# A change to a kernel

A Trainium2 kernel in raw Bass. Each change is traced through the code before it is run; then its result is given, and at the end why.

## The inputs

From the reference program:

~~~python
kernel_name = 'mk_flamingo_gated_d1_seqx_r4_fb8cf6'
~~~

The reference program's inputs, by name, type and shape:

~~~text
x: float32 [16, 256, 512]
ctx_2048: float32 [16, 256, 512]
g_xattn: float32 [1]
g_ffn: float32 [1]
L0_xattn_ssm_kernel: float32 [32, 512]
L0_xattn_D: float32 [32]
L0_ffn_conv_w: float32 [512, 2]
L0_ffn_Wq: float32 [512, 256]
L0_ffn_Wk: float32 [512, 256]
L0_ffn_Wv: float32 [512, 512]
L0_ffn_Wg: float32 [512, 512]
L0_ffn_router_w: float32 [16, 32, 2]
L0_ffn_Wout: float32 [512, 512]
~~~

## The kernel

This version passes the check below. Parts that the changes do not touch are left out, as marked.

~~~python
from contextlib import ExitStack
import numpy as np
import concourse.bass as bass
from concourse import mybir
ALU = mybir.AluOpType
ACT = mybir.ActivationFunctionType
F32 = mybir.dt.float32
F32R = mybir.dt.float32r
AX_X = mybir.AxisListType.X
P = 128
EPS = 1e-5
C_ID, C_MASK, C_RANK, C_COS, C_SIN, C_COLS = 0, 128, 256, 384, 400, 416
def view(ap, dims):
    return bass.AP(tensor=ap.tensor, offset=ap.offset, ap=[ap.ap[0]] + dims)
def can_wait(value):
    return not isinstance(value, int) or value > 0
def flamingo_gated_layer(nc, x, ctx_t, g_xattn, g_ffn, ssm_kernel, ssm_D, conv_w, Wq, Wk, Wv, Wg,
                         router_w, Wout, consts, out):
    NB, ROWS, L = x.shape
    HD = NB // 2
    NH = ROWS // HD
    CH = L // P
    RH, HDV, RATIO = router_w.shape
    DK = Wq.shape[1]
    HDK = DK // RH
    DV = Wv.shape[1]
    NROT = HD // 2
    PAIRS = RH // 2
    FULL = NROT * HD * NB
    HALF = HD // 2 * NB
    EXT = (HD + NROT) * NB
    ROW = HD * NB
    K0, LOG0 = DK, 2 * DK
    V0 = LOG0 + RH
    G0 = V0 + DV
    PROJ = G0 + DV
    xg = x.rearrange("b (h j) l -> h j b l", j=HD)
    og = out.rearrange("b (h j) l -> h j b l", j=HD)
    taps_dram = nc.dram_tensor("taps_dram", (NH, 2, P + L), F32, kind="Internal")
    with ExitStack() as stack:
        def sb(name, *free):
            return stack.enter_context(nc.sbuf_tensor(name, [P, *free], F32))
        def parts(name, *free):
            return [stack.enter_context(nc.sbuf_tensor(f"{name}_{k}", [P, *free], F32R)) for k in ("high", "low")]
        def setup_sb(name, *free):
            return setup.enter_context(nc.sbuf_tensor(name, [P, *free], F32))
        def sem(name):
            return stack.enter_context(nc.semaphore(name))
        const = sb("const", C_COLS)
        w_all_p = parts("w_all", CH, PROJ)
# ... lines 51 to 68 left out
        kv_pair = stack.enter_context(nc.sbuf_tensor("kv_pair", [P, 2, 2, CH, FULL + HALF], F32R))
        kv_p = [kv_pair[:, k, :, :, :] for k in range(2)]
        y_last = sb("y_last", CH, HALF)
        toep = stack.enter_context(nc.sbuf_tensor("toep", [P, 2, 2, L], F32R))
        z_terms = sb("z_terms", CH, 8 * ROW)
        x2 = sb("x2", 4, L)
        stats2 = sb("stats2", 6)
# ... lines 76 to 78 left out
        nmu2 = sb("nmu2", 1)
        nmr2 = sb("nmr2", 1)
        z = sb("z", L)
        ad = sb("ad", RH)
        u = sb("u", RH)
        sel = sb("sel", 2, RH, RATIO)
        th = sb("th", RH)
        th1 = sb("th1", RH)
        rth1 = sb("rth1", RH)
        ratio = sb("ratio", RH)
        eps_w = sb("eps_w", RH)
        o_var = sb("o_var", RH)
        o_ve = sb("o_ve", RH)
        o_rstd = sb("o_rstd", RH)
        setup = ExitStack()
        w_all = setup_sb("w_all", CH, PROJ)
        w_out = setup_sb("w_out", CH, L)
        w_tmp = z_terms[:, :, 0:DV]
        router = setup_sb("router", RH * HDV, RATIO)
        router_d = setup_sb("router_d", RH * HDV)
        taps = setup_sb("taps", P + L)
        taps_p = setup.enter_context(nc.sbuf_tensor("taps_p", [P, 2, P + L], F32R))
        setup.close()
        y_raw = sb("y_raw", CH, P)
        qk_sb = sb("qk_sb", 2 * RH, HDK)
        rot_a = sb("rot_a", 2 * RH, HDK)
        rot_b = sb("rot_b", 2 * RH, HDK)
        v_sb = sb("v_sb", DV)
        gate_sb = sb("gate_sb", DV)
        qke = sb("qke", 2 * RH, RATIO * HDK)
        qeT = sb("qeT", CH, P)
        keT = sb("keT", CH, P)
        att = sb("att", CH, CH, P)
        o_sq = sb("o_sq", RH, HDV)
        oT = sb("oT", CH, P)
        gated = sb("gated", DV)
        out_sb = sb("out_sb", 2, L)
        yT_p = parts("yT", CH, P)
        gatedT_p = parts("gatedT", CH, P)
        bank = [stack.enter_context(nc.psum_tensor(f"bank{i}", [P, 512], F32)) for i in range(8)]
        ident = const[:, C_ID:C_ID + P]
        mask = const[:, C_MASK:C_MASK + P]
        rank = const[:, C_RANK:C_RANK + P]
        s_taps_in, s_taps_out, s_consts, s_gates, s_wv, s_weights, s_wout = (
            sem(n) for n in ("s_taps_in", "s_taps_out", "s_consts", "s_gates", "s_wv", "s_weights", "s_wout"))
        s_x = [sem(f"s_x{i}") for i in range(2)]
        s_kx = [sem(f"s_kx{i}") for i in range(2)]
        s_toep = [sem(f"s_toep{i}") for i in range(2)]
        s_stored = [sem(f"s_stored{i}") for i in range(2)]
        taps_zero, taps_high, taps_ready, gates_ready, wout_ready = (
            sem("taps_zero"), sem("taps_high"), sem("taps_ready"), sem("gates_ready"), sem("wout_ready"))
        w_step, w_centred, w_high, w_ready, half_ready = (
            sem("w_step"), sem("w_centred"), sem("w_high"), sem("w_ready"), sem("half_ready"))
        conv_last_ps, last_copied, last_added = sem("conv_last_ps"), sem("last_copied"), sem("last_added")
        gatedT_ps, zT_ps, out_ps, logit_ps, q_ps, v_ps, g_ps, cnt_ps = (
            sem(n) for n in ("gatedT_ps", "zT_ps", "out_ps", "logit_ps", "q_ps", "v_ps", "g_ps", "cnt_ps"))
        conv_ps = [sem(f"conv_ps{i}") for i in range(CH)]
        qeT_ps, keT_ps, qT_ps, xo_ps, oT_ps, o_ps = (
            sem(n) for n in ("qeT_ps", "keT_ps", "qT_ps", "xo_ps", "oT_ps", "o_ps"))
        attn_ps = [sem(f"attn_ps{i}") for i in range(CH)]
        gatedT_high, y_cur, y_ready, th_ready, qk_copied, v_copied, gate_ready = (
            sem(n) for n in ("gatedT_high", "y_cur", "y_ready", "th_ready", "qk_copied", "v_copied", "gate_ready"))
        qeT_sb, keT_sb, qx_ready, oT_sb, o_squared = (
            sem(n) for n in ("qeT_sb", "keT_sb", "qx_ready", "oT_sb", "o_squared"))
        y_high = sem("y_high")
        kv_high = [sem(f"kv_high{i}") for i in range(CH)]
        kv_made = [sem(f"kv_made{i}") for i in range(CH)]
        rot_prod, rot_ready, rstd1_ready, rstd2_ready, o_rstd_ready = (
            sem(n) for n in ("rot_prod", "rot_ready", "rstd1_ready", "rstd2_ready", "o_rstd_ready"))
        kv_ready = [sem(f"kv_ready{i}") for i in range(CH)]
        mul_done = [sem(f"mul_done{i}") for i in range(CH)]
        mask_done = [sem(f"mask_done{i}") for i in range(CH)]
        y_low, gatedT_ready = sem("y_low"), sem("gatedT_ready")
        sum_done = [sem(f"sum_done{i}") for i in range(CH)]
# ... lines 153 to 159 left out
        FIRST, LAST = -2, NH
        def run(eng, step):
            def peeled(h):
                step(h // 2, h % 2, h % 4, 0 <= h - 1, 0 <= h < NH, 0 <= h + 1 < NH, h + 2 < NH)
            for h in range(FIRST, LAST + 1):
                peeled(h)
        SCORE_BANKS = (2, 4, 5, 3)
        PASSES = ((0, 0), (0, 1), (1, 0))
        block = stack.enter_context(nc.Block())
        @block.sync
        def _(eng):
            eng.dma_start(taps[0:NH, P:P + L], ssm_kernel).then_inc(s_taps_in, 16)
            eng.dma_start(d_tap[0:NH, :], ssm_D.rearrange("(h a) -> h a", a=1)).then_inc(s_taps_in, 16)
            eng.dma_start(kx[:, 0, :, :], ctx_t[0]).then_inc(s_kx[0], 16)
# ... lines 174 to 176 left out
            eng.wait_ge(taps_ready, 2)
            eng.dma_start(taps_dram.ap(), taps_p[0:NH, :, :].bitcast(F32)).then_inc(s_taps_out, 16)
            eng.wait_ge(s_taps_out, 16)
            def toeplitz(p, h):
                src = taps_dram.ap()[h, 0, :]
                src = bass.AP(tensor=src.tensor, offset=src.offset + 1, ap=[[1, P], [P + L, 2], [1, L]])
                eng.dma_start(toep[:, p, :, :].bitcast(F32), src).then_inc(s_toep[p], 16)
            def step(t, p, q, tail, back, front, pre):
                h = 2 * t + p
                if pre:
                    if not (isinstance(h, int) and h < -1):
                        if can_wait(h + 1):
                            eng.wait_ge(x2_ready, h + 1)
# ... lines 190 to 195 left out
                    if can_wait(h + 2):
                        eng.wait_ge(kv_made[CH - 1], h + 2)
                    eng.dma_start(kx[:, 1 - p, :, :], ctx_t[h + 3]).then_inc(s_kx[1 - p], 16)
                if tail:
                    eng.wait_ge(out_ready, h)
                    eng.dma_start(og[h - 1], out_sb[:, 1 - p, :]).then_inc(s_stored[1 - p], 16)
            run(eng, step)
            for p in range(2):
                eng.wait_ge(s_stored[p], 16 * (NH // 2))
        @block.tensor
        def _(eng):
            def transpose4(dst, src, last):
                for c in range(CH):
                    ins = nc.tensor.transpose(dst[:, c * P:(c + 1) * P], src(c), ident)
                ins.then_inc(last, 1)
            def add_transposed(h1):
                for c in range(CH):
                    eng.wait_ge(sum_done[max(c, 1)], h1 + 1)
                    for i in range(NROT):
                        ins = nc.tensor.matmul(bank[2][:, c * P:(c + 1) * P], z_terms[:, c, i * ROW:(i + 1) * ROW], ident,
                                               is_transpose=True, start=(c == 0 and i == 0), stop=(i == NROT - 1),
                                               skip_group_check=True)
                ins.then_inc(xo_ps, 1)
            def conv(p, lc, h1):
                for mc in range(lc + 1):
                    if lc == mc:
                        eng.wait_ge(kv_ready[mc], h1 + 1)
                    for i, (a, b) in enumerate(PASSES):
                        ins = nc.tensor.matmul(bank[lc % 2][:, :], toep[:, 1 - p, a, (lc - mc) * P:(lc - mc + 1) * P],
                                               kv_p[b][:, 1 - p, mc, 0:FULL],
                                               start=(mc == 0 and i == 0), stop=(mc == lc and i == len(PASSES) - 1))
                        if mc == lc and i == len(PASSES) - 1:
                            ins.then_inc(conv_ps[lc], 1)
            def conv_last(p, h1):
                eng.wait_ge(kv_ready[CH - 1], h1 + 1)
                both = bank[2][:, :].rearrange("p (k n) -> p k n", k=2)
                for diag in range(CH):
                    taps_block = slice(diag * P, (diag + 1) * P)
                    nc.tensor.matmul(both[:, :, diag * HALF:CH * HALF], toep[:, 1 - p, 0, taps_block],
                                     kv_pair[:, :, 1 - p, 0:CH - diag, FULL:FULL + HALF],
                                     start=(diag == 0), stop=False, skip_group_check=True)
                    ins = nc.tensor.matmul(both[:, 0, diag * HALF:CH * HALF], toep[:, 1 - p, 1, taps_block],
                                           kv_pair[:, 0, 1 - p, 0:CH - diag, FULL:FULL + HALF],
                                           start=False, stop=(diag == CH - 1), skip_group_check=True)
                ins.then_inc(conv_last_ps, 1)
            def project(dst, src_p, w_p, c0, cols, done, low_ready, value, passes=range(len(PASSES))):
                for i in passes:
                    a, b = PASSES[i]
                    if a == 1:
                        eng.wait_ge(low_ready, value)
                    for c in range(CH):
                        ins = nc.tensor.matmul(dst[:, 0:cols], src_p[a][:, c, :], w_p[b][:, c, c0:c0 + cols],
                                               start=(i == 0 and c == 0), stop=(i == len(PASSES) - 1 and c == CH - 1))
                        if i == len(PASSES) - 1 and c == CH - 1:
                            ins.then_inc(done, 1)
            eng.wait_ge(s_consts, 16)
            def step(t, p, q, tail, back, front, pre):
                h = 2 * t + p
                def attention_output():
                    for r in range(CH):
                        eng.wait_ge(mask_done[r], h)
                    eng.wait_ge(v_copied, h)
                    for c in range(CH):
                        for r in range(CH):
                            i = CH * c + r
                            ins = nc.tensor.matmul(bank[4][r * HDV:(r + 1) * HDV, c * P:(c + 1) * P],
                                                   v_sb[:, i * HDV:(i + 1) * HDV], att[:, r, c, :], start=True, stop=True)
                    ins.then_inc(oT_ps, 1)
                def scores():
                    eng.wait_ge(qeT_sb, h + 1)
# ... lines 266 to 270 left out
                    for c in range(CH):
                        for r in range(CH):
# ... lines 273 to 275 left out
                            if c == CH - 1:
                                ins.then_inc(attn_ps[r], 1)
                if back:
                    eng.wait_ge(z_ready, h + 1)
# ... lines 280 to 282 left out
                if front:
                    eng.wait_ge(s_toep[1 - p], 16 * (t + p + 1))
                    if can_wait(h + 1):
                        eng.wait_ge(mul_done[2], h + 1)
                    conv(p, 0, h + 1)
                    if can_wait(h + 1):
                        eng.wait_ge(mul_done[3], h + 1)
                    conv(p, 1, h + 1)
                if tail:
                    attention_output()
                if front:
                    eng.wait_ge(mul_done[0], h + 2)
                    conv(p, 2, h + 1)
                if tail:
# ... lines 297 to 304 left out
                if back:
                    if isinstance(h, int) and h == 0:
                        eng.wait_ge(w_ready, CH)
                    eng.wait_ge(y_high, h + 1)
                    if can_wait(h):
                        eng.wait_ge(mask_done[3], h)
                    project(bank[3], yT_p, w_all_p, 0, DK, q_ps, y_low, h + 1, passes=(0, 1))
                    if can_wait(h - 1):
                        eng.wait_ge(out_ready, h - 1)
                    project(bank[6], yT_p, w_all_p, K0, DK + RH, logit_ps, y_low, h + 1, passes=(0, 1))
                    project(bank[3], yT_p, w_all_p, 0, DK, q_ps, y_low, h + 1, passes=(2,))
                    project(bank[6], yT_p, w_all_p, K0, DK + RH, logit_ps, y_low, h + 1, passes=(2,))
                if front:
                    eng.wait_ge(mul_done[1], h + 2)
                    conv(p, 3, h + 1)
                if back:
                    eng.wait_ge(u_ready, h + 1)
                    eng.wait_ge(qk_copied, h + 1)
                    nc.tensor.matmul(bank[6][:, 0:RH], rank, u[:, :], start=True, stop=True).then_inc(cnt_ps, 1)
                if pre:
                    eng.wait_ge(qn_ready, h + 3)
                    if front:
                        eng.wait_ge(mul_last, h + 2)
                    transpose4(bank[2], lambda c: qn[:, c * P:(c + 1) * P], qT_ps)
                if back:
                    if can_wait(h):
                        eng.wait_ge(o_normed, h)
                    project(bank[4], yT_p, w_all_p, V0, DV, v_ps, y_low, h + 1)
                if tail:
                    eng.wait_ge(gated_ready, h)
                    if back:
                        eng.wait_ge(y_conv, h + 1)
                    else:
                        eng.wait_ge(keT_sb, h)
                    transpose4(bank[7], lambda c: gated[:, c * P:(c + 1) * P], gatedT_ps)
                if front:
                    if pre:
                        eng.wait_ge(qx_ready, h + 3)
                    add_transposed(h + 1)
                if back:
                    if can_wait(h):
                        eng.wait_ge(mask_done[2], h)
                    project(bank[5], yT_p, w_all_p, G0, DV, g_ps, y_low, h + 1)
                    eng.wait_ge(qke_ready, h + 1)
                    transpose4(bank[3], lambda c: qke[:, 4 * c:4 * c + 4, :], qeT_ps)
                    if tail:
                        eng.wait_ge(gatedT_ready, h)
                    transpose4(bank[7], lambda c: qke[:, RH + 4 * c:RH + 4 * c + 4, :], keT_ps)
                if tail:
                    if isinstance(h, int) and h == 1:
                        eng.wait_ge(w_ready, CH + 1)
                    eng.wait_ge(gatedT_high, h)
                    if back:
                        eng.wait_ge(ratio_ready, h + 1)
                    else:
                        eng.wait_ge(out_ready, h - 1)
                    project(bank[6], gatedT_p, w_out_p, 0, L, out_ps, gatedT_ready, h)
                if back:
                    scores()
            run(eng, step)
        @block.scalar
        def _(eng):
# ... lines 367 to 374 left out
            def weights_high(c):
                if c == 0:
                    eng.wait_ge(s_weights, 48)
                    eng.wait_ge(w_centred, 1)
                eng.activation(w_all_p[0][:, c, :], w_all[:, c, :], ACT.Copy).then_inc(w_high, 1)
            def output_weights_high():
                eng.wait_ge(s_wout, 16)
                eng.wait_ge(gates_ready, 1)
                eng.activation(w_out[:, :, :], w_out[:, :, :], ACT.Copy, scale=gates[:, 1:2]).then_inc(wout_ready, 1)
                eng.wait_ge(wout_ready, 1)
                eng.activation(w_out_p[0][:, :, :], w_out[:, :, :], ACT.Copy).then_inc(w_high, 1)
            def extend(dst, src, done):
                psum = src[:, :].rearrange("p (c n) -> p c n", c=CH)
                eng.activation(dst[:, :, 0:ROW], psum, ACT.Copy)
                eng.activation(dst[:, :, ROW:EXT], psum[:, :, 0:EXT - ROW], ACT.Copy).then_inc(done, 1)
            eng.wait_ge(taps_zero, 2)
            eng.activation(taps_p[0:NH, 0, :], taps[0:NH, :], ACT.Copy).then_inc(taps_high, 1)
            def kv_round(p, c, h2):
                eng.wait_ge(kv_made[c], h2 + 1)
                if can_wait(h2 - 1):
                    eng.wait_ge(conv_ps[CH - 1], h2 - 1)
                    eng.wait_ge(conv_last_ps, h2 - 1)
                eng.activation(kv_p[0][:, p, c, :], kv[:, c % 2, :], ACT.Copy).then_inc(kv_high[c], 1)
            def step(t, p, q, tail, back, front, pre):
# ... lines 399 to 403 left out
                if back:
# ... lines 405 to 409 left out
                    for c in range(CH):
                        ins = eng.activation(y_raw[:, c, :], bank[7][:, c * P:(c + 1) * P], ACT.Copy,
                                             scale=w_conv[:, c, 1:2])
                    ins.then_inc(y_cur, 1)
                if pre:
                    kv_round(p, 0, h + 2)
# ... lines 416 to 429 left out
                if back:
                    eng.wait_ge(y_conv, h + 1)
                    if can_wait(h):
                        eng.wait_ge(g_ps, h)
                    eng.activation(yT_p[0][:, :, :], y_raw[:, :, :], ACT.Silu).then_inc(y_high, 1)
                    eng.wait_ge(y_high, h + 1)
                    eng.activation(y_raw[:, :, :], y_raw[:, :, :], ACT.Silu).then_inc(y_ready, 1)
                if tail:
                    eng.wait_ge(o_ps, h)
# ... lines 439 to 457 left out
                if back:
# ... lines 459 to 472 left out
                    eng.activation(th1[:, :], th[:, :], ACT.Copy, bias=1.0).then_inc(th1_ready, 1)
                if pre:
                    eng.wait_ge(rstd1_ready, h + 3)
                    eng.activation(nmr1[:, :], nmu1[:, :], ACT.Copy, scale=rstd1[:, 0:1]).then_inc(nmr1_ready, 1)
# ... lines 477 to 482 left out
                    if can_wait(h + 1):
                        eng.wait_ge(mul_last, h + 1)
                        eng.wait_ge(mul_done[CH - 1], h + 1)
                    extend(qx[:, p, :, :], bank[2], qx_ready)
                if back:
                    eng.wait_ge(v_ps, h + 1)
                    if can_wait(h):
                        eng.wait_ge(oT_ps, h)
                    eng.activation(v_sb[:, :], bank[4][:, :], ACT.Copy).then_inc(v_copied, 1)
                if tail:
                    eng.wait_ge(gatedT_ps, h)
                    if can_wait(h - 1):
                        eng.wait_ge(out_ps, h - 1)
                    eng.activation(gatedT_p[0][:, :, :], bank[7][:, :].rearrange("p (c n) -> p c n", c=CH), ACT.Copy
                                   ).then_inc(gatedT_high, 1)
                if pre:
                    kv_round(p, 2, h + 2)
                    kv_round(p, 3, h + 2)
                if back:
                    eng.wait_ge(g_ps, h + 1)
                    if can_wait(h):
                        eng.wait_ge(gated_ready, h)
                    eng.activation(gate_sb[:, :], bank[5][:, :], ACT.Silu).then_inc(gate_ready, 1)
                if back:
                    eng.wait_ge(qeT_ps, h + 1)
                    if can_wait(h):
                        for r in range(CH):
                            eng.wait_ge(attn_ps[r], h)
                    eng.activation(qeT[:, :, :], bank[3][:, :].rearrange("p (c n) -> p c n", c=CH), ACT.Copy
                                   ).then_inc(qeT_sb, 1)
                    eng.wait_ge(keT_ps, h + 1)
                    eng.activation(keT[:, :, :], bank[7][:, :].rearrange("p (c n) -> p c n", c=CH), ACT.Copy
                                   ).then_inc(keT_sb, 1)
                if front:
                    eng.wait_ge(rstd2_ready, h + 2)
                    eng.activation(nmr2[:, :], nmu2[:, :], ACT.Copy, scale=rstd2[:, 0:1]).then_inc(nmr2_ready, 1)
                    if can_wait(h + 1):
                        eng.wait_ge(zT_ps, h + 1)
                    eng.wait_ge(nmr2_ready, h + 2)
                    eng.activation(z[:, :], x2[:, (q + 1) % 4, :], ACT.Identity, scale=rstd2[:, 0:1], bias=nmr2[:, 0:1]
                                   ).then_inc(z_ready, 1)
            run(eng, step)
        @block.gpsimd
        def _(eng):
            eng.memset(minus_half[:, :], -0.5).then_inc(half_ready, 1)
            eng.wait_ge(half_ready, 1)
            eng.wait_ge(s_consts, 16)
            def products(t, p, c, h2):
                if c == 0:
                    eng.wait_ge(s_kx[p], 16 * (t + 2))
                if c >= 2:
                    eng.wait_ge(kv_ready[c - 2], h2 + 1)
                elif can_wait(h2):
                    eng.wait_ge(kv_ready[c + 2], h2)
                eng.tensor_tensor(view(kv[:, c % 2, 0:FULL], [[ROW, NROT], [1, ROW]]),
                                  view(kx[:, p, c, 0:ROW], [[0, NROT], [1, ROW]]),
                                  view(kx[:, p, c, 0:ROW], [[NB, NROT], [1, ROW]]), ALU.mult)
                eng.tensor_tensor(kv[:, c % 2, FULL:FULL + HALF], kx[:, p, c, 0:HALF],
                                  kx[:, p, c, HALF:2 * HALF], ALU.mult).then_inc(kv_made[c], 1)
            def kv_rest(p, c, h2):
                eng.wait_ge(kv_high[c], h2 + 1)
                eng.tensor_tensor(kv_p[1][:, p, c, :], kv[:, c % 2, :], kv_p[0][:, p, c, :].bitcast(F32), ALU.subtract
                                  ).then_inc(kv_ready[c], 1)
            def rsqrt(dst, src, n, ready, value, done):
                eng.wait_ge(ready, value)
                eng.tensor_tensor(dst[:, 0:n], src[:, 0:n], minus_half[:, 0:n], ALU.pow).then_inc(done, 1)
            def step(t, p, q, tail, back, front, pre):
                h = 2 * t + p
                if pre:
# ... lines 552 to 559 left out
                if back:
# ... lines 561 to 566 left out
                    for a in range(2):
                        s = const[:, C_SIN + a * hf:C_SIN + a * hf + 1]
                        eng.tensor_tensor(rot_b[:, :, a * hf:(a + 1) * hf], qk_sb[:, :, (1 - a) * hf:(2 - a) * hf],
                                          view(s, [[0, 2 * RH], [1, hf]]), ALU.mult).then_inc(rot_prod, 1)
                    eng.wait_ge(rot_prod, 3 * h + 3)
                    eng.tensor_tensor(rot_a[:, :, :], rot_a[:, :, :], rot_b[:, :, :], ALU.add).then_inc(rot_ready, 1)
                if pre:
                    products(t, p, 2, h + 2)
# ... lines 575 to 582 left out
        def _(eng):
            eng.memset(taps[0:NH, 0:P], 0.0).then_inc(taps_zero, 1)
            eng.wait_ge(s_taps_in, 32)
            eng.tensor_tensor(taps[0:NH, P:P + 1], taps[0:NH, P:P + 1], d_tap[0:NH, :], ALU.add).then_inc(taps_zero, 1)
            eng.memset(u[:, :], 0.0).then_inc(taps_ready, 1)
            eng.wait_ge(taps_high, 1)
            eng.tensor_tensor(taps_p[0:NH, 1, :], taps[0:NH, :], taps_p[0:NH, 0, :].bitcast(F32), ALU.subtract
                              ).then_inc(taps_ready, 1)
            def prepare_weights():
                wv = w_all[:, :, V0:V0 + DV]
                eng.wait_ge(s_wv, 32)
                eng.tensor_tensor(router_d[:, :], router[:, :, 1], router[:, :, 0], ALU.subtract).then_inc(w_step, 1)
                eng.wait_ge(w_step, 1)
                eng.tensor_tensor(w_tmp, wv, view(router_d[:, 0:1], [[0, CH], [1, DV]]), ALU.mult
                                  ).then_inc(w_step, 1)
                eng.wait_ge(w_step, 2)
                for c in range(CH):
                    eng.tensor_reduce(w_all[:, c, LOG0:LOG0 + RH],
                                  w_tmp[:, c, :].rearrange("p (h v) -> p h v", v=HDV), AX_X, ALU.add
                                      ).then_inc(w_step, 1)
                for c in range(CH):
                    eng.tensor_reduce(w_mean[:, c, :], wv[:, c, :].rearrange("p (h v) -> p h v", v=HDV), AX_X, ALU.add
                                      ).then_inc(w_step, 1)
                eng.wait_ge(w_step, 2 + 2 * CH)
                eng.tensor_scalar(w_mean[:, :, :], w_mean[:, :, :], 1.0 / HDV, None, ALU.mult).then_inc(w_step, 1)
                eng.wait_ge(w_step, 3 + 2 * CH)
                for c in range(CH):
                    per_head = wv[:, c, :].rearrange("p (h v) -> p h v", v=HDV)
                    ins = eng.tensor_tensor(per_head, per_head, view(w_mean[:, c, 0:1], [[1, RH], [0, HDV]]), ALU.subtract)
                ins.then_inc(w_centred, 1)
            def weights_low(c):
                eng.wait_ge(w_high, c + 1)
                eng.tensor_tensor(w_all_p[1][:, c, :], w_all[:, c, :], w_all_p[0][:, c, :].bitcast(F32), ALU.subtract
                                  ).then_inc(w_ready, 1)
            def output_weights_low():
                eng.wait_ge(w_high, CH + 1)
                eng.tensor_tensor(w_out_p[1][:, :, :], w_out[:, :, :], w_out_p[0][:, :, :].bitcast(F32), ALU.subtract
                                  ).then_inc(w_ready, 1)
            def multiply(p, lc, h1):
                eng.wait_ge(conv_ps[lc], h1 + 1)
                if lc == 0:
                    eng.wait_ge(qx_ready, h1 + 1)
                    if can_wait(h1):
                        eng.wait_ge(xo_ps, h1)
                q = qx[:, 1 - p, lc, 0:1]
                y = bank[lc % 2]
                eng.tensor_tensor(view(z_terms[:, lc, 0:1], [[ROW, NROT], [1, ROW]]),
                                  view(y[:, 0:1], [[ROW, NROT], [1, ROW]]),
                                  view(q, [[NB, NROT], [1, ROW]]), ALU.mult)
                first = 4 * ROW + NB
                eng.tensor_tensor(view(z_terms[:, lc, first:first + 1], [[ROW + NB, NROT - 1], [1, ROW]]),
                                  view(y[:, ROW:ROW + 1], [[ROW, NROT - 1], [1, ROW]]),
                                  view(q, [[0, NROT - 1], [1, ROW]]), ALU.mult).then_inc(mul_done[lc], 1)
            def add_halves(chunks, h1):
                eng.wait_ge(mul_last, h1 + 1)
                eng.wait_ge(mul_done[chunks.stop - 1], h1 + 1)
                half = NROT * ROW
                eng.tensor_tensor(z_terms[:, chunks, 0:half], z_terms[:, chunks, 0:half], z_terms[:, chunks, half:2 * half],
                                  ALU.add).then_inc(sum_done[chunks.stop - 1], 1)
            def mask_scores(r):
                eng.tensor_tensor(att[:, r, :, :], bank[SCORE_BANKS[r]][:, :].rearrange("p (c n) -> p c n", c=CH),
                                  view(mask[:, 0:1], [[0, CH], [1, P]]), ALU.mult).then_inc(mask_done[r], 1)
            def expand():
                eng.tensor_tensor(view(qke[:, 0, 0:1], [[RATIO * HDK, 2 * RH], [HDK, RATIO], [1, HDK]]),
                                  view(rot_a[:, 0, 0:1], [[HDK, 2 * RH], [0, RATIO], [1, HDK]]),
                                  view(sel[:, 0, 0, 0:1], [[RATIO, 2 * RH], [1, RATIO], [0, HDK]]),
                                  ALU.mult).then_inc(qke_ready, 1)
            def multiply_last(p, h1):
                eng.wait_ge(conv_last_ps, h1 + 1)
                both = bank[2][:, :].rearrange("p (k c n) -> p k c n", k=2, c=CH)
                eng.wait_ge(last_copied, h1 + 1)
                eng.tensor_tensor(y_last[:, :, :], both[:, 0, :, :], y_last[:, :, :], ALU.add).then_inc(last_added, 1)
                eng.wait_ge(last_added, h1 + 1)
                y = view(y_last[:, 0, 0:1], [[HALF, CH], [NB, 4], [1, NB]])
                q = qx[:, 1 - p, 0, :]
                a, b = 4 * ROW, 7 * ROW + HALF
                eng.tensor_tensor(view(z_terms[:, 0, a:a + 1], [[8 * ROW, CH], [ROW + NB, 4], [1, NB]]), y,
                                  view(q[:, HALF:HALF + 1], [[EXT, CH], [NB, 4], [1, NB]]), ALU.mult)
                eng.tensor_tensor(view(z_terms[:, 0, b:b + 1], [[8 * ROW, CH], [NB, 4], [1, NB]]), y,
                                  view(q[:, 0:1], [[EXT, CH], [NB, 4], [1, NB]]), ALU.mult).then_inc(mul_last, 1)
            def step(t, p, q, tail, back, front, pre):
                h = 2 * t + p
                setup_step = isinstance(h, int) and h == -1
                if front:
                    multiply(p, 0, h + 1)
                if back:
                    eng.wait_ge(y_cur, h + 1)
                    for c in range(CH):
                        cur = y_raw[:, c, :].rearrange("p (j l) -> p j l", l=NB)[:, :, 1:NB]
                        prev = bank[7][:, c * P:(c + 1) * P].rearrange("p (j l) -> p j l", l=NB)[:, :, 0:NB - 1]
                        ins = eng.scalar_tensor_tensor(out=cur, in0=prev, scalar=w_conv[:, c, 0:1], in1=cur,
                                                       op0=ALU.mult, op1=ALU.add)
                    ins.then_inc(y_conv, 1)
                if front:
                    multiply(p, 1, h + 1)
# ... lines 678 to 684 left out
                if tail:
                    eng.wait_ge(o_squared, h)
                    eng.tensor_reduce(o_var[:, :], o_sq[:, :, :], AX_X, ALU.add).then_inc(o_summed, 1)
                    eng.wait_ge(o_summed, h)
                    eng.wait_ge(eps_ready, h)
                    eng.scalar_tensor_tensor(out=o_ve[:, :], in0=o_var[:, :], scalar=1.0 / HDV, in1=eps_w[:, :],
                                             op0=ALU.mult, op1=ALU.add).then_inc(o_ve_ready, 1)
                if pre:
                    eng.wait_ge(s_x[p], 16 * (t + 2))
                    eng.bn_stats(stats1[:, :], x_in[:, p, :]).then_inc(bn1_done, 1)
# ... lines 695 to 700 left out
                    eng.tensor_scalar(nmu1[:, :], mv1[:, 0:1], -1.0, None, ALU.mult)
                    eng.tensor_scalar(ve1[:, :], mv1[:, 1:2], EPS, None, ALU.add).then_inc(ve1_ready, 1)
                if front:
                    multiply(p, 2, h + 1)
                if front:
                    multiply_last(p, h + 1)
                if back:
                    eng.wait_ge(ad_ready, h + 1)
                    if can_wait(h):
                        eng.wait_ge(cnt_ps, h)
                        eng.wait_ge(qke_ready, h)
                    d = view(bank[6][:, DK:DK + 1], [[0, 2], [1, RH]])
                    eng.tensor_scalar(sel[:, :, :, 0], d, 0.0, None, ALU.is_le)
                    eng.tensor_scalar(sel[:, :, :, 1], d, 0.0, None, ALU.is_gt)
                    eng.tensor_scalar(u[:, :], bank[6][:, DK:DK + RH], 0.0, 0.5, ALU.is_gt, ALU.subtract).then_inc(u_ready, 1)
                if setup_step:
                    weights_low(2)
                if isinstance(h, int) and h == 0:
                    output_weights_low()
                if isinstance(h, int) and h == -2:
                    prepare_weights()
                    weights_low(0)
                if front:
                    add_halves(slice(0, 2), h + 1)
                if tail:
                    eng.wait_ge(o_rstd_ready, h)
                    if can_wait(h - 1):
                        eng.wait_ge(gatedT_ps, h - 1)
                    eng.tensor_tensor(gated[:, :].rearrange("p (a n) -> p a n", n=HDV),
                                      bank[4][:, :].rearrange("p (a n) -> p a n", n=HDV),
                                      view(o_rstd[:, 0:1], [[1, RH], [0, HDV]]), ALU.mult).then_inc(o_normed, 1)
                    eng.wait_ge(o_normed, h)
                    eng.wait_ge(gate_ready, h)
                    eng.tensor_tensor(gated[:, :], gated[:, :], gate_sb[:, :], ALU.mult).then_inc(gated_ready, 1)
                if back:
                    eng.wait_ge(th1_ready, h + 1)
                    eng.reciprocal(rth1[:, :], th1[:, :]).then_inc(rth1_ready, 1)
                if front:
                    multiply(p, 3, h + 1)
                    add_halves(slice(2, 3), h + 1)
                    add_halves(slice(3, 4), h + 1)
                if back:
                    eng.wait_ge(cnt_ps, h + 1)
                    eng.wait_ge(rth1_ready, h + 1)
                    eng.tensor_tensor(ratio[:, :], rth1[:, :], bank[6][:, 0:RH], ALU.mult).then_inc(ratio_ready, 1)
                if tail:
                    eng.wait_ge(gatedT_high, h)
                    eng.tensor_tensor(gatedT_p[1][:, :, :], bank[7][:, :].rearrange("p (c n) -> p c n", c=CH),
                                      gatedT_p[0][:, :, :].bitcast(F32), ALU.subtract).then_inc(gatedT_ready, 1)
                if back:
                    eng.wait_ge(rot_ready, h + 1)
                    if can_wait(h):
                        eng.wait_ge(keT_ps, h)
                        eng.wait_ge(qeT_ps, h)
                    expand()
                if front:
                    eng.wait_ge(xo_ps, h + 2)
                    if isinstance(h, int) and h == -1:
                        eng.wait_ge(gates_ready, 1)
                    eng.scalar_tensor_tensor(out=x2[:, (q + 1) % 4, :], in0=bank[2][:, :], scalar=gates[:, 0:1],
                                             in1=x_in[:, 1 - p, :], op0=ALU.mult, op1=ALU.add).then_inc(x2_ready, 1)
                    eng.wait_ge(x2_ready, h + 2)
                    eng.bn_stats(stats2[:, :], x2[:, (q + 1) % 4, :]).then_inc(bn2_done, 1)
                    eng.wait_ge(bn2_done, h + 2)
                    eng.memset(held[:, :], 0.0)
                    eng.bn_aggr(mv2[:, :], stats2[:, :]).then_inc(mv2_done, 1)
                    eng.wait_ge(mv2_done, h + 2)
                    if can_wait(h + 1):
                        eng.wait_ge(z_ready, h + 1)
                    eng.tensor_scalar(nmu2[:, :], mv2[:, 0:1], -1.0, None, ALU.mult)
                    eng.tensor_scalar(ve2[:, :], mv2[:, 1:2], EPS, None, ALU.add).then_inc(ve2_ready, 1)
                if back:
                    eng.wait_ge(ratio_ready, h + 1)
                    eng.scalar_tensor_tensor(out=eps_w[:, :], in0=ratio[:, :], scalar=4 * EPS, in1=ratio[:, :],
                                             op0=ALU.mult, op1=ALU.mult).then_inc(eps_ready, 1)
                if setup_step:
                    weights_low(3)
                if isinstance(h, int) and h == 0:
                    eng.wait_ge(w_ready, CH + 1)
                if tail:
                    eng.wait_ge(out_ps, h)
                    if not isinstance(h, int) or h >= 3:
                        eng.wait_ge(s_stored[1 - p], 16 * (t + p - 1))
                    eng.tensor_tensor(out_sb[:, 1 - p, :], bank[6][:, :], x2[:, (q - 1) % 4, :], ALU.add
                                      ).then_inc(out_ready, 1)
                if back:
                    for r in range(CH):
                        eng.wait_ge(attn_ps[r], h + 1)
                        if r == 0 and can_wait(h):
                            eng.wait_ge(oT_ps, h)
                        mask_scores(r)
            run(eng, step)
def shape_constants(NB, HDK):
    p = np.arange(P)
    pos = p % NB
    same = (p[:, None] // NB == p[None, :] // NB) & (pos[:, None] <= pos[None, :])
    inv = (np.float32(1.0) / np.float32(10000.0) ** (np.arange(0, HDK, 2, dtype=np.float32) / np.float32(HDK)))
    f = pos[:, None].astype(np.float32) * inv[None, :].astype(np.float32)
    cos, sin = np.cos(f), np.sin(f)
    rank = same + np.diag(pos + 1.0)
    parts = [np.eye(P), same * HDK ** -0.5, rank, cos, cos, -sin, sin]
    return np.concatenate([a.astype(np.float32) for a in parts], axis=1)
_NAMES = ["x", "ctx_2048", "g_xattn", "g_ffn", "L0_xattn_ssm_kernel", "L0_xattn_D", "L0_ffn_conv_w", "L0_ffn_Wq",
          "L0_ffn_Wk", "L0_ffn_Wv", "L0_ffn_Wg", "L0_ffn_router_w", "L0_ffn_Wout"]
def context_columns(ctx, HD, NH):
    NB, ROWS, L = ctx.shape
    a = ctx.reshape(NB, NH, HD, L // P, P)[..., ::-1].transpose(1, 4, 3, 2, 0)
    a = np.concatenate([a, a[:, :, :, :HD // 2]], axis=3)
    return np.ascontiguousarray(a.reshape(NH, P, L // P, (HD + HD // 2) * NB))
def kernel(**inputs):
# ... lines 811 to 814 left out
    for name in _NAMES:
# ... lines 816 to 820 left out
        args.append(nc.dram_tensor(f"in_{name}", a.shape, mybir.dt.from_np(a.dtype), kind="ExternalInput").ap())
    c = shape_constants(inputs["x"].shape[0], inputs["L0_ffn_Wq"].shape[1] // inputs["L0_ffn_router_w"].shape[0])
    arrays["shape_consts"] = c
    args.append(nc.dram_tensor("shape_consts", c.shape, F32, kind="ExternalInput").ap())
    args.append(nc.dram_tensor("out_x", inputs["x"].shape, F32, kind="ExternalOutput").ap())
# ... lines 826 to 829 left out
~~~

## The check

Each version is built for the chip and then run in the instruction-level simulator with its race detector on. The run must end, and the outputs must be finite and agree with the reference within bounds. A version can fail by a data race, a semaphore race, a deadlock, NaN or inf, wrong values, a read of memory that it has not written, or a refusal by the build. The simulator fills memory that was never written with NaN and refuses most reads of bytes that still belong to an earlier tile. The race detector takes semaphore waits and drains, with what follows from them, as order. Queue order serves between TensorE's matmuls and transposes, except in the row-tile case below; on another engine it does not order a compute instruction's write after an earlier compute instruction's read, whatever the distance. It also counts as data races, when nothing orders them, two engines on one PSUM bank and 32-partition quadrant, reads included; two matmuls from different row tiles of one tiling mode into one bank and quadrant; and two Pool instructions in which different Q7 cores both read or both write the same 16 partitions, the cores being counted from each operand's start partition. A wait on an engine's compute instruction covers its earlier compute instructions. Most reads of SBUF or PSUM bytes last written under another tensor's name are refused, padding included.

## Change 1, to the kernel above

~~~diff
--- before.py
+++ after.py
@@ -91,15 +91,16 @@
         o_ve = sb("o_ve", RH)
         o_rstd = sb("o_rstd", RH)
         setup = ExitStack()
+        taps = setup_sb("taps", P + L)
+        taps_p = setup.enter_context(nc.sbuf_tensor("taps_p", [P, 2, P + L], F32R))
         w_all = setup_sb("w_all", CH, PROJ)
         w_out = setup_sb("w_out", CH, L)
         w_tmp = z_terms[:, :, 0:DV]
         router = setup_sb("router", RH * HDV, RATIO)
         router_d = setup_sb("router_d", RH * HDV)
-        taps = setup_sb("taps", P + L)
-        taps_p = setup.enter_context(nc.sbuf_tensor("taps_p", [P, 2, P + L], F32R))
         setup.close()
         y_raw = sb("y_raw", CH, P)
+        z_sum = y_raw
         qk_sb = sb("qk_sb", 2 * RH, HDK)
         rot_a = sb("rot_a", 2 * RH, HDK)
         rot_b = sb("rot_b", 2 * RH, HDK)
@@ -208,13 +209,10 @@
                 for c in range(CH):
                     ins = nc.tensor.transpose(dst[:, c * P:(c + 1) * P], src(c), ident)
                 ins.then_inc(last, 1)
-            def add_transposed(h1):
+            def transpose_sums(h1):
                 for c in range(CH):
-                    eng.wait_ge(sum_done[max(c, 1)], h1 + 1)
-                    for i in range(NROT):
-                        ins = nc.tensor.matmul(bank[2][:, c * P:(c + 1) * P], z_terms[:, c, i * ROW:(i + 1) * ROW], ident,
-                                               is_transpose=True, start=(c == 0 and i == 0), stop=(i == NROT - 1),
-                                               skip_group_check=True)
+                    eng.wait_ge(sum_done[c], h1 + 1)
+                    ins = nc.tensor.transpose(bank[2][:, c * P:(c + 1) * P], z_sum[:, c, :], ident)
                 ins.then_inc(xo_ps, 1)
             def conv(p, lc, h1):
                 for mc in range(lc + 1):
@@ -337,14 +335,15 @@
                     else:
                         eng.wait_ge(keT_sb, h)
                     transpose4(bank[7], lambda c: gated[:, c * P:(c + 1) * P], gatedT_ps)
+                if back:
+                    if can_wait(h):
+                        eng.wait_ge(mask_done[2], h)
+                    project(bank[5], yT_p, w_all_p, G0, DV, g_ps, y_low, h + 1)
                 if front:
                     if pre:
                         eng.wait_ge(qx_ready, h + 3)
-                    add_transposed(h + 1)
-                if back:
-                    if can_wait(h):
-                        eng.wait_ge(mask_done[2], h)
-                    project(bank[5], yT_p, w_all_p, G0, DV, g_ps, y_low, h + 1)
+                    transpose_sums(h + 1)
+                if back:
                     eng.wait_ge(qke_ready, h + 1)
                     transpose4(bank[3], lambda c: qke[:, 4 * c:4 * c + 4, :], qeT_ps)
                     if tail:
@@ -495,14 +494,13 @@
                         eng.wait_ge(out_ps, h - 1)
                     eng.activation(gatedT_p[0][:, :, :], bank[7][:, :].rearrange("p (c n) -> p c n", c=CH), ACT.Copy
                                    ).then_inc(gatedT_high, 1)
-                if pre:
-                    kv_round(p, 2, h + 2)
-                    kv_round(p, 3, h + 2)
                 if back:
                     eng.wait_ge(g_ps, h + 1)
                     if can_wait(h):
                         eng.wait_ge(gated_ready, h)
                     eng.activation(gate_sb[:, :], bank[5][:, :], ACT.Silu).then_inc(gate_ready, 1)
+                if pre:
+                    kv_round(p, 2, h + 2)
                 if back:
                     eng.wait_ge(qeT_ps, h + 1)
                     if can_wait(h):
@@ -513,6 +511,8 @@
                     eng.wait_ge(keT_ps, h + 1)
                     eng.activation(keT[:, :, :], bank[7][:, :].rearrange("p (c n) -> p c n", c=CH), ACT.Copy
                                    ).then_inc(keT_sb, 1)
+                if pre:
+                    kv_round(p, 3, h + 2)
                 if front:
                     eng.wait_ge(rstd2_ready, h + 2)
                     eng.activation(nmr2[:, :], nmu2[:, :], ACT.Copy, scale=rstd2[:, 0:1]).then_inc(nmr2_ready, 1)
@@ -623,7 +623,7 @@
                 if lc == 0:
                     eng.wait_ge(qx_ready, h1 + 1)
                     if can_wait(h1):
-                        eng.wait_ge(xo_ps, h1)
+                        eng.wait_ge(sum_done[CH - 1], h1)
                 q = qx[:, 1 - p, lc, 0:1]
                 y = bank[lc % 2]
                 eng.tensor_tensor(view(z_terms[:, lc, 0:1], [[ROW, NROT], [1, ROW]]),
@@ -633,12 +633,13 @@
                 eng.tensor_tensor(view(z_terms[:, lc, first:first + 1], [[ROW + NB, NROT - 1], [1, ROW]]),
                                   view(y[:, ROW:ROW + 1], [[ROW, NROT - 1], [1, ROW]]),
                                   view(q, [[0, NROT - 1], [1, ROW]]), ALU.mult).then_inc(mul_done[lc], 1)
-            def add_halves(chunks, h1):
+            def sum_terms(c, h1):
                 eng.wait_ge(mul_last, h1 + 1)
-                eng.wait_ge(mul_done[chunks.stop - 1], h1 + 1)
-                half = NROT * ROW
-                eng.tensor_tensor(z_terms[:, chunks, 0:half], z_terms[:, chunks, 0:half], z_terms[:, chunks, half:2 * half],
-                                  ALU.add).then_inc(sum_done[chunks.stop - 1], 1)
+                eng.wait_ge(mul_done[c], h1 + 1)
+                if can_wait(h1):
+                    eng.wait_ge(xo_ps, h1)
+                eng.tensor_reduce(z_sum[:, c, :], view(z_terms[:, c, 0:1], [[1, ROW], [ROW, 2 * NROT]]), AX_X, ALU.add
+                                  ).then_inc(sum_done[c], 1)
             def mask_scores(r):
                 eng.tensor_tensor(att[:, r, :, :], bank[SCORE_BANKS[r]][:, :].rearrange("p (c n) -> p c n", c=CH),
                                   view(mask[:, 0:1], [[0, CH], [1, P]]), ALU.mult).then_inc(mask_done[r], 1)
@@ -721,7 +722,8 @@
                     prepare_weights()
                     weights_low(0)
                 if front:
-                    add_halves(slice(0, 2), h + 1)
+                    sum_terms(0, h + 1)
+                    sum_terms(1, h + 1)
                 if tail:
                     eng.wait_ge(o_rstd_ready, h)
                     if can_wait(h - 1):
@@ -737,8 +739,14 @@
                     eng.reciprocal(rth1[:, :], th1[:, :]).then_inc(rth1_ready, 1)
                 if front:
                     multiply(p, 3, h + 1)
-                    add_halves(slice(2, 3), h + 1)
-                    add_halves(slice(3, 4), h + 1)
+                    sum_terms(2, h + 1)
+                    sum_terms(3, h + 1)
+                if back:
+                    eng.wait_ge(rot_ready, h + 1)
+                    if can_wait(h):
+                        eng.wait_ge(keT_ps, h)
+                        eng.wait_ge(qeT_ps, h)
+                    expand()
                 if back:
                     eng.wait_ge(cnt_ps, h + 1)
                     eng.wait_ge(rth1_ready, h + 1)
@@ -747,12 +755,6 @@
                     eng.wait_ge(gatedT_high, h)
                     eng.tensor_tensor(gatedT_p[1][:, :, :], bank[7][:, :].rearrange("p (c n) -> p c n", c=CH),
                                       gatedT_p[0][:, :, :].bitcast(F32), ALU.subtract).then_inc(gatedT_ready, 1)
-                if back:
-                    eng.wait_ge(rot_ready, h + 1)
-                    if can_wait(h):
-                        eng.wait_ge(keT_ps, h)
-                        eng.wait_ge(qeT_ps, h)
-                    expand()
                 if front:
                     eng.wait_ge(xo_ps, h + 2)
                     if isinstance(h, int) and h == -1:
~~~

### Trace

1. Hunks in order.
 - Allocation: `taps` and `taps_p` move to the front of the setup stack, ahead of `w_all`, `w_out`, `router` and `router_d`. `z_sum = y_raw` is a second Python name for one tensor.
 - PE: `add_transposed` becomes `transpose_sums`, one transpose per chunk from `z_sum` into bank 2, waiting on `sum_done[c]`.
 - PE: the gate projection into bank 5 moves ahead of these transposes.
 - ACT: `kv_round(p, 2, ...)` moves after the gate Silu, `kv_round(p, 3, ...)` after the `keT` copy.
 - DVE: `multiply` at `lc == 0` waits on `sum_done[CH - 1]` instead of `xo_ps`.
 - DVE: `add_halves` becomes `sum_terms(c)`, a reduce of 8 terms into `z_sum[:, c, :]`, with waits on `mul_last`, `mul_done[c]`, `xo_ps`.
 - DVE: four `sum_terms` calls; `expand()` with its waits moves ahead of `ratio`.

2. Sizes from the code. A bank holds 512 and is viewed as CH by P, so CH = 4 and L = 512. `v_sb` takes a whole bank: DV = 512. Output rows `r * HDV` for r up to 3 fill 128 partitions: HDV = 32, RH = 16. `4 * c:4 * c + 4` of `qke` is a 128-column slice, so RATIO * HDK = 32. `sel[..., 0]` and `sel[..., 1]` give RATIO = 2 and HDK = 16; the cosine columns 384 to 400 agree. DK = 256. PROJ = 512 + 16 + 512 + 512 = 1552. ROW = 128, because its transpose fills bank 2's partitions.

3. Does `z_sum` collide with the other uses of `y_raw`? In step h, ACT writes `y_raw`, DVE adds the convolution, ACT applies Silu, and the low part of `yT` is formed by `y_low`. DVE reaches `sum_terms(0, h + 1)` after `eng.wait_ge(ad_ready, h + 1)`. That value comes from the bank 6 logits, whose pass (1, 0) follows `eng.wait_ge(low_ready, value)` with `y_low` at h+1. The overwrite therefore follows the last read.
 The next write of `y_raw`, in step h+1, comes after ACT's own `eng.wait_ge(rstd2_ready, h + 2)`. That follows `x2`, which follows `xo_ps` at h+2, so the transposes have read `z_sum`. Closed in both directions.

4. Is the sum right? The view `[[1, ROW], [ROW, 2 * NROT]]` reduces the inner 8 blocks for each of 128 columns. These are the same eight blocks that the halves and the accumulating transposes summed. The output is SBUF fp32. `mul_last` covers the blocks written by `multiply_last` for every chunk. Reuse of `z_terms` from step to step: the only reader there is now DVE's reduce, and `sum_done[CH - 1]` at h1 covers it and the earlier reduces. Closed.

5. Can the moves block? PE's bank 5 projection needs `mask_done[2]` of h and `y_low`; neither depends on this step's `xo_ps`. `expand` needs `rot_ready` from Pool, and DVE then still reaches `gatedT_ready`, which PE needs before the `keT` transposes. ACT's `kv_round(3)` follows `keT_ps`, for which PE needs `qke_ready` and `gatedT_ready`, both ahead of DVE's `xo_ps` wait. Pool's surrounding lines are left out; the printed lines show no cycle.

6. The allocation. Both stacks begin just after `o_rstd`; offsets in bytes per partition from there.
 Setup, after: `taps` 0–2560, `taps_p` 2560–7680, `w_all` (4 * 1552 * 4 = 24832) 7680–32512, `w_out` (8192) 32512–40704, `router` 40704–44800, `router_d` 44800–46848.
 Lasting tensors: `y_raw` 0–2048, `qk_sb` –4096, `rot_a` –6144, `rot_b` –8192, `v_sb` –10240, `gate_sb` –12288, `qke` –16384, `qeT` –18432, `keT` –20480, `att` –28672, `o_sq` –30720, `oT` –32768, `gated` –34816, `out_sb` –38912, `yT_high` 38912–40960, `yT_low` –43008, `gatedT` –47104.

7. At h = -1 only `front` and `pre` hold, so only `z_sum` of the lasting group is written, at 0–2048, inside `taps`. Is `taps` dead? Its readers precede `taps_ready` = 2, which Sync waits for before storing; the Toeplitz loads follow `s_taps_out`, PE waits on `s_toep`, and DVE on `conv_ps`. Ordered. In the old layout these bytes were `w_all` chunk 0, so the move serves this first write.

8. At h = 0 `back` begins and ACT writes `yT_p[0]`, bytes 38912–40960. These now cover the last 1792 bytes of `w_out`, 38912–40704. Is `w_out` dead by then? DVE at h == 0 calls `output_weights_low()`, which reads `w_out[:, :, :]`. Before the change `w_out` lay at 24832–33024, under `att`, `o_sq`, `oT` and the start of `gated`. Those are first written after that call, `att` behind the guard `eng.wait_ge(w_ready, CH + 1)`. `yT` then lay over `router_d`, `taps` and `taps_p`, which were spent.

9. Order of the two accesses at h = 0. DVE's queue puts `eng.wait_ge(ad_ready, h + 1)` ahead of `output_weights_low()`. `ad_ready` = 1 follows `logit_ps`, which follows PE's `eng.wait_ge(y_high, h + 1)`, and that is raised by the very write of `yT_p[0]`. So on every schedule the `yT_high` write comes first and the `w_out` read second. The line that raises `ad_ready` is left out, but DVE reads the logits from bank 6 directly behind it.

10. Which kind of failure? The call of `output_weights_high` is left out. If ACT runs it before the activation that raises `y_cur`, the accesses are ordered: ACT's `y_conv` wait covers its earlier reads through `y_cur`, and DVE's read is ordered after the write. There is then no race; DVE reads, under `w_out`, bytes last written as `yT_high`. If it runs after the `yT` Silu in step 0, its own in-place activation reads clobbered bytes, or the load itself is unordered with the Silu, which would be a race.

11. Weighing. The reduce, the alias and the moved waits hold. The reordered setup stack fails: `w_out` is still live when `yT_high` takes its tail, and the order is fixed by `ad_ready`. The forecast is a refused read of bytes holding another tensor's data in step h = 0; a data race is the less likely form.

Verdict before the run: it reads memory that it has not written, or goes out of bounds (chance of passing: 5 in 100).

### Result

The version failed with a data race.

~~~text
RaceCondition: Single-core race (core 0)
WRITE(yT_high) without proper synchronization with prior op WRITE(w_out) that updates s_wout to 16, but this WRITE only waited on s_wout >= 0. The prior op is SDMA packets on HWDGE queue of Activation (qActDynamicHW) engines 0,1,2,3,4,5,6,7,8,9,10,11,12,13,14,15 (#8 on engine 0).
Prior Instruction I-7006 : ACT DMACopy out=[dt.float32@w_out_set:[[2048, 128], [512, 4], [1, 512]]] in=[dt.float32@in_L0_ffn_Wout_set:[[512, 128], [65536, 4], [1, 512]]] queue=qActDynamicHW mode=Copy oob_is_err=True cce_op=AluOpType.bypass single_packet=False ant_dge_precooked=True  update:S[s_wout]+=16
Current Instruction I-7061 : ACT Activation wait:S[y_conv]>=1 out=[dt.float32r@yT_high_set:[[512, 128], [1, 512]]] in=[dt.float32@y_raw_set:[[512, 128], [1, 512]], 0, 1, 0] func=ActivationFunctionType.Silu  update:S[y_high]++1
~~~

## Trying a fix

Step 8 found the overlap, and step 10's last alternative is the race: the `w_out` load raising `s_wout` to 16 is unordered with the `yT_high` Silu, which waits only on `y_conv`. A repair must take `w_out` off bytes 38912–40960; restoring the setup order does so.

~~~diff
--- before.py
+++ after.py
@@ -92,6 +92,4 @@
         o_rstd = sb("o_rstd", RH)
         setup = ExitStack()
-        taps = setup_sb("taps", P + L)
-        taps_p = setup.enter_context(nc.sbuf_tensor("taps_p", [P, 2, P + L], F32R))
         w_all = setup_sb("w_all", CH, PROJ)
         w_out = setup_sb("w_out", CH, L)
@@ -99,4 +97,6 @@
         router = setup_sb("router", RH * HDV, RATIO)
         router_d = setup_sb("router_d", RH * HDV)
+        taps = setup_sb("taps", P + L)
+        taps_p = setup.enter_context(nc.sbuf_tensor("taps_p", [P, 2, P + L], F32R))
         setup.close()
         y_raw = sb("y_raw", CH, P)
~~~

`w_out` returns to 24832–33024, clear of `yT_high`. The new risk is `z_sum` at 0–2048 over `w_all` chunk 0 at h = -1. `weights_low(0)` ends that chunk's use at h = -2, behind `w_high`, and the `mul_last` wait in `sum_terms` covers that earlier DVE read. `expand()` first writes `qke` at h = 0, after `weights_low(3)`. The space total is unchanged. A hidden fault in left-out lines remains possible, but a pass is likely. Chance of passing: 88 in 100.

The patched version passed the check.

The run confirms that restoring the setup order cures the fault; it was not run on a chip. No order is added. Given up is only the change's placement of `taps` and `taps_p`. "A repair must take `w_out` off bytes 38912–40960" is too strong: moving `yT_high` off the bytes of `w_out` would also serve.

## Why change 1 failed

A DMA's data has landed only at its full completion count, as the Trainium skill's page on DMA states. A tensor placed over the load's destination therefore needs its first write ordered after that count. Before the change, `yT_high` at 38912–40960 lay over `router_d` and `taps`, both spent. On a chip, `output_weights_low` would likely read `w_out` after the Silu write, and a late load would overwrite `yT_high`.

The trace in hindsight. Steps 6, 8 and 9 hold: they give the overlap and put the Silu write ahead of the read in `output_weights_low`. Step 10 allows for a load "unordered with the Silu, which would be a race", but step 11 calls a data race "the less likely form". No printed wait supports that weighing. The one printed wait on `s_wout` is inside `output_weights_high`, whose call is left out, so the printed lines alone did not settle the form.

Step 7 ends with "so the move serves this first write". The move was not needed for it: in the old layout bytes 0–2048 were `w_all` chunk 0, spent after `weights_low(0)` at h = -2, and the patched version passes with that layout.

The message reports no refused read. The one that was forecast would be another effect of the same overlap, not a second fault.

To carry over. When scratch tensors that share bytes with later tensors are reordered, recompute every overlap in bytes. For each, check that the new tensor's first write is ordered after the old tensor's DMA load as well as after its last read or write by an engine.
